# A change to a kernel

A Trainium2 kernel in Tile for eight cores. Each change is traced through the code before it is run; then its result is given, and at the end why.

## The inputs

From the reference program:

~~~python
kernel_name = 'mk_decoder_postln_d1_seqx_r4_b69df2'
~~~

The reference program's inputs, by name, type and shape, before any split over the cores:

~~~text
x: bfloat16 [4, 1024, 256]
ctx_1024: bfloat16 [4, 77, 256]
L0_attn_Wq: bfloat16 [256, 256]
L0_attn_bq: bfloat16 [256]
L0_attn_Wk: bfloat16 [256, 64]
L0_attn_bk: bfloat16 [64]
L0_attn_Wv: bfloat16 [256, 64]
L0_attn_bv: bfloat16 [64]
L0_attn_Wo: bfloat16 [256, 256]
L0_attn_bo: bfloat16 [256]
L0_xattn_Wq: bfloat16 [256, 256]
L0_xattn_bq: bfloat16 [256]
L0_xattn_Wk: bfloat16 [256, 256]
L0_xattn_bk: bfloat16 [256]
L0_xattn_Wv: bfloat16 [256, 256]
L0_xattn_bv: bfloat16 [256]
L0_xattn_Wo: bfloat16 [256, 256]
L0_xattn_bo: bfloat16 [256]
L0_ffn_w1: bfloat16 [1024, 256]
L0_ffn_b1: bfloat16 [1024]
L0_ffn_w2: bfloat16 [256, 1024]
L0_ffn_b2: bfloat16 [256]
~~~

## The kernel

This version passes the check below. Parts that the changes do not touch are left out, as marked.

~~~python
from concourse.libnrt import PhysicalAddress, get_dma_mask_from_physical, logical_to_physical_core_id
import numpy as np
from concourse import mybir, bass
from concourse.masks import make_identity
ALU = mybir.AluOpType
ACT = mybir.ActivationFunctionType
AX = mybir.AxisListType
BF = mybir.dt.bfloat16
F32 = mybir.dt.float32
F16 = mybir.dt.float16
PSUM = bass.MemoryType.PSUM
RG = [list(range(8))]
NK = 77
def input_shard_spec():
    return {
        "x": (("core_a", "core_b"), None, None),
        "ctx_1024": (("core_a", "core_b"), None, None),
    }
def _rope_table():
    inv = (1.0 / 10000.0 ** (np.arange(0, 16, 2, dtype=np.float32) / np.float32(16))).astype(np.float32)
    fr = np.arange(1024, dtype=np.float32)[:, None] * inv[None, :]
    c, s = np.cos(fr).T, np.sin(fr).T
    t = np.concatenate([c, -c, -s, s], 0)
    return np.tile(t, (4, 1)).astype(np.float16)
def _sel():
    d = np.zeros((128, 4, 128), np.float32)
    for g in range(4):
        for rep in range(8):
            for j in range(16):
                d[32 * g + j, g, rep * 16 + j] = 1
                d[32 * g + 16 + j, g, rep * 16 + j] = 1
    return d.reshape(128, 512)
def _selc():
    d = np.zeros((128, 64), np.float32)
    for i in range(128):
        if i % 32 < 16:
            d[i, 16 * (i // 32) + i % 32] = 1
            d[i + 16, 16 * (i // 32) + i % 32] = 1
    return d
def _nblk():
    d = np.zeros((128, 3, 24), np.float32)
    for k in range(3):
        for i in range(128):
            d[i, k, 8 * k + i // 16] = 1
    return d.reshape(128, 72)
def _headmask():
    m = np.zeros((128, 10, 16), np.float32)
    for r in range(16 * NK):
        m[r % 128, r // 128, r // NK] = 1
    return m.reshape(128, 160)
def kernel(tc, ins, outs):
# ... lines 52 to 57 left out
    A = lambda n: ins["L0_attn_" + n]
    X = lambda n: ins["L0_xattn_" + n]
    W = lambda n: ins["L0_ffn_" + n]
# ... lines 61 to 77 left out
    with tc.sbuf_pool(name="const", bufs=1) as cp, \
         tc.tile_pool(name="work", bufs=2) as wk, \
         tc.tile_pool(name="ps", bufs=2, space=PSUM) as ps:
        def T(shape, dt, name, tag=None):
            return cp.tile(shape, dt, name=name, tag=tag or name)
        mp_used = [0]
        def MP(shape, dt, name="m"):
            mp_used[0] += 1
            return ps.tile(shape, dt, name=name, tag="m", bufs=2)
        def SP(shape, dt, name="s"):
            return ps.tile(shape, dt, name=name, tag="s", bufs=2)
        V, S, P, PE = nc.vector, nc.scalar, nc.gpsimd, nc.tensor
# ... lines 90 to 96 left out
        wv_n = T([128, 2, 64], BF, "wv_n")
        wo_n = T([128, 2, 256], BF, "wo_n")
        bq_r = T([1, 256], BF, "bq_r")
        bk_r = T([1, 64], BF, "bk_r")
# ... lines 101 to 107 left out
        xw, xb = {}, {}
        for n in ("Wk", "Wq", "Wv", "Wo"):
            xw[n] = T([128, 2, 256], BF, "x" + n)
        for n in ("bk", "bq", "bv", "bo"):
# ... lines 112 to 146 left out
        dps = ps.tile([128, 512], F32, name="dps", tag="dps", bufs=1)
        def warm(n, k=1):
            for _ in range(k):
                PE.matmul(dps[:, 0:n], lhsT=dz[:, 0:128], rhs=dz[:, 0:n], start=True, stop=True)
        def permute(eng, dst, src, n):
            s = src.rearrange("p (h j two) -> p h j two", j=8, two=2)
            d = dst.rearrange("p (h a j) -> p h a j", a=4, j=8)
            for a, o in ((0, 0), (1, 1), (2, 1), (3, 0)):
                eng.tensor_copy(d[:, :, a, :], s[:, :, :, o])
        ET = mybir.EngineType
        ms = tc.manual_schedule(engines={ET.Activation, ET.PE, ET.DVE, ET.Pool})
        ms.__enter__()
        i0, i1 = offs["id"][0], offs["ha"][1]
        nc.sync.dma_start(out=xs[:, 0:4, :], in_=xv[:, 0:4, :])
# ... lines 161 to 176 left out
        nc.sync.dma_start(out=xw["Wv"][:], in_=kc(X("Wv")))
        nc.sync.dma_start(out=wo_n[:], in_=kc(A("Wo")))
        nc.sync.dma_start(out=xw["Wo"][:], in_=kc(X("Wo")))
        nc.sync.dma_start(out=xb["bv"][:], in_=X("bv")[None, :])
        nc.sync.dma_start(out=xb["bo"][:], in_=X("bo")[None, :])
# ... lines 182 to 184 left out
        V.memset(dz[:], 0.0)
        warm(512, 6)
        pid = nc.partition_id()
        par = nc.snap(pid % 2)
# ... lines 189 to 213 left out
        for eng, a_, o_ in ((V, 0, 0), (S, 1, 1), (V, 3, 0), (S, 2, 1)):
            (eng.copy if eng is S else eng.tensor_copy)(wqv[:, :, a_, :], wqs[:, :, :, o_])
        kps = []
        for hf in range(2):
# ... lines 218 to 221 left out
        bcol_p = ps.tile([128, 8], F32, name="bcol_p", tag="o", bufs=1)
# ... lines 223 to 229 left out
        def q_proj(g2):
            qp = SP([128, 2, 512], F32, "qp")
            qps.append(qp)
            for i in range(2):
                g = 2 * g2 + i
                for c in range(2):
                    PE.matmul(qp[:, i, :], lhsT=wqp[:, c, 128 * g:128 * g + 128], rhs=xT[:, c, par_q], start=(c == 0), stop=(c == 1))
        def q_rope(g):
            V.scalar_tensor_tensor(qcs[:, g, :], qps[g // 2][:, g % 2, :], bcol[:, 1 + g:2 + g], rope[:, par_q], op0=ALU.add, op1=ALU.mult)
        def q_split(eng, g):
            for a_ in range(2):
                eng.tensor_scalar(qz[:, g, a_, :], qcs[:, g, :], haf[:, a_:a_ + 1], None, op0=ALU.mult)
        def k_rep(g, hf):
            krp = MP([128, 512], F32, "krp")
            PE.matmul(krp[:], lhsT=sel[:, g, :], rhs=kcs[:, hf * 512:hf * 512 + 512], start=True, stop=True)
            S.copy(krep[:, g, hf * 512:hf * 512 + 512], krp[:])
        def q_square(g2):
            qsq_p = SP([128, 512], F32, "qsq_p")
            for i in range(2):
                PE.matmul(qsq_p[64 * i:64 * i + 64, :], lhsT=selc, rhs=qcs[:, 2 * g2 + i, :], start=True, stop=True, tile_position=(0, 64 * i))
            S.activation(sq[:, g2, :], qsq_p[:], ACT.Square)
# ... lines 251 to 254 left out
        ksq_p = ps.tile([128, 512], F32, name="ksq_p", tag="o", bufs=1)
# ... lines 256 to 265 left out
        nrm_p = ps.tile([24, 512], F32, name="nrm_p", tag="o", bufs=1)
# ... lines 267 to 287 left out
        V.tensor_copy(mask[:], m2t[:, bass.ds(par, 64, step=2)])
        warm(512, 2)
        cb_p = MP([128, 1], F32, "cb_p")
        PE.matmul(cb_p[:], lhsT=cneg[:], rhs=qk2[:, 4:5], start=True, stop=True)
        cb = T([128, 1], F32, "cb")
        V.tensor_scalar(cb[:], cb_p[:], -70.0, 70.0, op0=ALU.min, op1=ALU.add)
        ms.__exit__(None, None, None)
        ms = tc.manual_schedule(engines={ET.Activation, ET.PE})
        ms.__enter__()
        P.tensor_scalar(vaug[0:1, 7, 3, 31:32], cb[0:1, :], 0.0, 1.0, op0=ALU.mult, op1=ALU.add)
        P.tensor_copy(bvr[:].rearrange("p (g r d) -> p g r d", g=4, r=4),
# ... lines 299 to 307 left out
        def late_krep():
            for g in range(1, 4):
                k_rep(g, 1)
                yield 4
        bvc = T([128, 4], BF, "bvc")
        crow = T([1, 256], BF, "crow")
        crow_b = T([128, 256], F32, "crow_b")
        xcrow = T([1, 256], BF, "xcrow")
        wT = {n: T([128, 2, 256], BF, n + "T") for n in ("Wk", "Wv", "Wo")}
        ctxT = T([128, 2, NK], BF, "ctxT")
        crep = T([128, 2, 16, NK], BF, "crep")
# ... lines 319 to 328 left out
        for t in range(10):
            n = min(128, 1232 - 128 * t)
            hw.append(((128 * t) // NK, (128 * t + n - 1) // NK + 1))
        def const_row(wmat, col0, brow, dst):
            p = MP([1, 256], F32, "crp")
            for c in range(2):
                PE.matmul(p[:], lhsT=bvc[:, col0 + c:col0 + c + 1], rhs=wmat[:, c, :], start=(c == 0), stop=False)
            PE.matmul(p[:], lhsT=ones[0:1, 0:1], rhs=brow[:], start=False, stop=True)
            V.tensor_copy(dst[:], p[:])
        def transpose_w(name):
            tp = MP([128, 2, 256], BF, "tpw")
            for ci in range(2):
                for co in range(2):
                    PE.transpose(tp[:, ci, 128 * co:128 * co + 128], xw[name][:, co, 128 * ci:128 * ci + 128], ident)
            V.tensor_copy(wT[name][:], tp[:])
        def setup_x():
            ctp = MP([128, 2, NK + 1], BF, "ctp")
# ... lines 346 to 360 left out
            for co in range(2):
                for c in range(2):
                    PE.matmul(kxp[:, co, :], lhsT=wT["Wk"][:, c, 128 * co:128 * co + 128], rhs=ctxT[:, c, :], start=(c == 0), stop=(c == 1))
            for co in range(2):
                V.tensor_scalar(kx[:, co, :], kxp[:, co, :], xbk[:, co:co + 1], None, op0=ALU.add)
# ... lines 366 to 422 left out
            for t0 in (0, 4, 7):
                ts = range(t0, (4, 7, 10)[(0, 4, 7).index(t0)])
                vp_ = MP([128, 4, 48], F32, "vp_")
                for t in ts:
                    n = min(128, 1232 - 128 * t)
                    h0, h1 = hw[t]
                    for c in range(2):
                        PE.matmul(vp_[0:n, t - t0, 0:16 * (h1 - h0)], lhsT=crf[:, c, 128 * t:128 * t + n], rhs=wT["Wv"][:, c, 16 * h0:16 * h1], start=(c == 0), stop=(c == 1))
                for t in ts:
                    n = min(128, 1232 - 128 * t)
# ... lines 433 to 437 left out
        def setup_rows():
# ... lines 439 to 443 left out
            yield
            transpose_w("Wo")
            yield
            const_row(wo_n, 0, bo_r, crow)
            yield
            const_row(wT["Wo"], 2, xb["bo"], xcrow)
            yield
            crb = MP([128, 256], F32, "crb")
            PE.matmul(crb[:], lhsT=ones[0:1, 0:128], rhs=crow[:], start=True, stop=True)
            V.tensor_copy(crow_b[:], crb[:])
            yield
            for t in range(4):
                P.tensor_tensor(x_res[:, t, :], x_own[:, t, :], crow_b[:], ALU.add)
        MAGIC = 1536.0
        sw = T([128, 4], F32, "sw")
        wl = T([128, 2], F32, "wl")
        w8 = T([128, 8, 2], F32, "w8")
        wmine = T([128, 512], BF, "wmine")
        wall = T([128, 8, 512], BF, "wall")
        b1c = T([128, 8], F32, "b1c")
        over127 = T([128, 128], F32, "over127")
        P.memset(over127[:], 1.0 / 127.0)
        def quant(eng, dst, src, inv, tmp):
            eng.tensor_scalar(tmp, src, inv, MAGIC, op0=ALU.mult, op1=ALU.add)
            eng.tensor_scalar(dst, tmp, MAGIC, None, op0=ALU.subtract)
        def to_all(dst, src):
            with tc.collective(replica_groups=RG, shared_outs=[dst[:]], sems=1) as cw:
                inc = cw.remote_dma_broadcast_einops(dst[:], src[:], remote_sem=cw.sems[0], repeat="R p f -> S p R f")
                cw.wait_inc(cw.sems[0], inc, acquire=[dst[:]])
        def setup_ffn():
            V.tensor_reduce(wl[:], wsl[:].rearrange("p (a n) -> p a n", a=2), axis=AX.X, op=ALU.max, apply_absolute_value=True)
            V.tensor_scalar(wl[:], wl[:], 1e-6, None, op0=ALU.max)
            to_all(w8, wl)
            b1p = MP([128, 8], BF, "b1p")
            PE.transpose(b1p[:], b1_r[:], ident[0:8, 0:8])
            V.tensor_copy(b1c[:], b1p[:])
            yield 14
            wm = T([128, 2], F32, "wm")
            V.tensor_reduce(wm[:], w8[:].rearrange("p r a -> p a r"), axis=AX.X, op=ALU.max)
            dgw = T([128, 2, 128], F32, "dgw")
            for a in range(2):
                V.tensor_scalar(dgw[:, a, :], identf[:], wm[:, a:a + 1], None, op0=ALU.mult)
            yield 2
            mp = MP([128, 2, 128], F32, "gs_w")
            PE.matmul(mp[:], lhsT=over127[:], rhs=dgw[:], start=True, stop=True)
            V.tensor_reduce(sw[:, 0:2], mp[:], axis=AX.X, op=ALU.max)
            V.reciprocal(sw[:, 2:4], sw[:, 0:2])
            yield
            wq = T([128, 512], BF, "wq", "xs")
            wqt = T([128, 512], F16, "wqt", "xT")
            for a in range(2):
                quant(V, wq[:, 256 * a:256 * a + 256], wsl[:, 256 * a:256 * a + 256], sw[:, 2 + a:3 + a], wqt[:, 256 * a:256 * a + 256])
            yield 2
            tp = MP([128, 512], BF, "tpf")
            for k in range(4):
                PE.transpose(tp[:, 128 * k:128 * k + 128], wq[:, 128 * k:128 * k + 128], ident)
            V.tensor_copy(wmine[:], tp[:])
            to_all(wall, wmine)
        def layer_norm(src, dst, tag, kept=None, fine=False):
            st = wk.tile([128, 6], F32, name="st", tag="st" + tag)
            mv = kept[1] if kept else wk.tile([128, 2], F32, name="mv", tag="mv" + tag)
            V.bn_stats(st[:], src)
            V.bn_aggr(mv[:], st[:])
            ve = kept[2] if kept else wk.tile([128, 2], F32, name="ve", tag="ve" + tag)
            V.tensor_scalar(ve[:, 0:1], mv[:, 1:2], 1e-5, None, op0=ALU.add)
            P.tensor_tensor(ve[:, 1:2], ve[:, 0:1], nhalf[:], ALU.pow)
            yield 2
            if fine:
                yield
            V.tensor_scalar(dst, src, mv[:, 0:1], ve[:, 1:2], op0=ALU.subtract, op1=ALU.mult)
        def transpose_tile(src, dst):
            for _ in transpose_steps(src, dst):
                pass
        def transpose_steps(src, dst):
            tp = MP([128, 2, 128], BF, "ttp")
            for c in range(2):
                PE.transpose(tp[:, c, :], src[:, 128 * c:128 * c + 128], ident)
            yield
            V.tensor_copy(dst, tp[:])
        x_res = T([128, 4, 256], F32, "x_res")
        x1 = T([128, 4, 256], BF, "x1")
        x1T = T([128, 2, 512], BF, "x1T")
        x2 = T([128, 4, 256], BF, "x2")
        x2T = T([128, 2, 512], BF, "x2T")
        xmx = T([128, 5], F32, "xmx")
        P.memset(xmx[:, 4:5], 1e-6)
        kept = (T([128, 256], F32, "r_k"), T([128, 2], F32, "mv_k"), T([128, 2], F32, "ve_k"))
        osb = T([128, 4, 512], BF, "osb")
        rcs = T([128, 8, 16], F32, "rcs")
        def proj_ln(on, w, brow, res, dst, tag, kept=None, fine=False):
            oT = wk.tile([128, 2, 128], BF, name="oT", tag="oT" + tag)
            if fine:
                yield from transpose_steps(on, oT[:])
            else:
                transpose_tile(on, oT[:])
            yield
            yp = MP([128, 256], F32, "yp")
            for c in range(2):
                PE.matmul(yp[:], lhsT=oT[:, c, :], rhs=w[:, c, :], start=(c == 0), stop=(c == 1 and brow is None))
            if brow is not None:
                PE.matmul(yp[:], lhsT=ones[0:1, 0:128], rhs=brow[:], start=False, stop=True)
            if fine:
                yield
            r = kept[0] if kept else wk.tile([128, 256], F32, name="r", tag="r" + tag)
            V.tensor_tensor(r[:], yp[:], res, ALU.add)
            if fine == 2:
                yield
            yield from layer_norm(r[:], dst, tag, kept, fine)
        def post_self(t, fine=False):
            op_ = MP([128, 4, 128], BF, "op_")
            for g in range(4):
                PE.transpose(op_[:, g, :], osb[:, g, 128 * t:128 * t + 128], ident)
            if fine:
                yield
            ov = op_[:].rearrange("p g (h d) -> p (g h) d", d=32)
            sm = wk.tile([128, 16], F32, name="sm", tag="sm")
            V.tensor_scalar(sm[:], ov[:, :, 16], 1e-33, None, op0=ALU.max)
            V.reciprocal(rcs[:, t, :], sm[:])
            on = wk.tile([128, 256], BF, name="on", tag="on")
            V.tensor_tensor(on[:].rearrange("p (h d) -> p h d", d=16), ov[:, :, 0:16], rcs[:, t, :].unsqueeze(2).broadcast_to([128, 16, 16]), ALU.mult)
            yield 2
            yield from proj_ln(on, wo_n, None, x_res[:, t, :], x1[:, t, :], "a", fine=fine)
            yield
            yield from (transpose_steps if fine else whole)(x1[:, t, :], x1T[:, :, 128 * t:128 * t + 128])
        def whole(src, dst):
            transpose_tile(src, dst)
            yield from ()
        flags = []
        fl = T([128, 2], F32, "fl")
        def flag_vec():
            V.tensor_reduce(fl[:, 0:1], rcs[:].rearrange("p t h -> p (t h)"), axis=AX.X, op=ALU.max)
            V.tensor_scalar(fl[:, 0:1], fl[:, 0:1], 1e-31, vmx[:], op0=ALU.mult, op1=ALU.max)
            V.tensor_scalar(fl[:, 1:2], fl[:, 0:1], 1.0, None, op0=ALU.is_gt)
        fli = T([1, 1], mybir.dt.int32, "fli")
        def flag_sum():
            fl_p = MP([1, 1], F32, "fl_p")
            PE.matmul(fl_p[:], lhsT=fl[:, 1:2], rhs=onec[:], start=True, stop=True)
            V.tensor_copy(fli[:], fl_p[:])
        def flag_load():
            flags.append(nc.values_load(fli[0:1, 0:1], min_val=0, max_val=128))
        pxs = {}
        def post_cross(t, fine=False):
            px = pxs[t]
            op_ = SP([128, 16, 17], F32, "xo")
            PE.matmul(op_[:], lhsT=px[:, 0, :], rhs=vblk[:, 0].rearrange("p h d -> p (h d)"), start=True, stop=False, skip_group_check=True)
            for u in range(1, 10):
                h0, h1 = hw[u]
                n = min(128, 1232 - 128 * u)
                PE.matmul(op_[:, h0:h1, :], lhsT=px[0:n, u, :], rhs=vblk[0:n, u, h0:h1, :], start=False, stop=(u == 9), skip_group_check=True)
            if fine:
                yield
            rc = rcs[:, 4 + t, :]
            sm = wk.tile([128, 16], F32, name="sm2", tag="sm2")
            V.tensor_scalar(sm[:], op_[:, :, 16], 1e-33, None, op0=ALU.max)
            V.reciprocal(rc, sm[:])
            if fine and t != 3:
                yield
            on = wk.tile([128, 256], BF, name="on2", tag="on2")
            V.tensor_tensor(on[:].rearrange("p (h d) -> p h d", d=16), op_[:, :, 0:16], rc.unsqueeze(2).broadcast_to([128, 16, 16]), ALU.mult)
            yield 2
            if t == 3:
                tail = proj_ln(on, wT["Wo"], xcrow, x1[:, t, :], x2[:, t, :], "b", kept)
                flag_vec()
                next(tail)
                yield
                flag_sum()
                next(tail)
                flag_load()
                return
            yield from proj_ln(on, wT["Wo"], xcrow, x1[:, t, :], x2[:, t, :], "b", fine=2 if fine else False)
            if fine:
                yield
            V.tensor_reduce(xmx[:, t:t + 1], x2[:, t, :], axis=AX.X, op=ALU.max, apply_absolute_value=True)
            yield
            yield from (transpose_steps if fine else whole)(x2[:, t, :], x2T[:, :, 128 * t:128 * t + 128])
        active = []
        named = {}
        turn = [0]
        def start(name, gen, rank=1):
            named[name] = [gen, turn[0] + 1, rank]
            active.append(named[name])
            active.sort(key=lambda e: e[2])
        def running(name):
            return name in named and named[name] in active
        def drain(name):
            if running(name):
                for _ in named[name][0]:
                    pass
                active.remove(named[name])
        def step(limit, cap=2):
            turn[0] += 1
            mp0 = mp_used[0]
            for ent in [e for e in active if e[1] <= turn[0]][:limit]:
                if mp_used[0] - mp0 >= cap:
                    break
                try:
                    ent[1] = turn[0] + (next(ent[0]) or 1)
                except StopIteration:
                    active.remove(ent)
        class Unit:
            need = ()
            def S(self): pass
            def E(self): pass
            def L(self): pass
        def attn_units(t0, nt, bank_js):
            qa, qb = 128 * t0, 128 * (t0 + nt)
            res = []
            for g in range(4):
                st = {}
                for bi, js in enumerate(bank_js):
                    bank = []
                    for j in js:
                        s = max(qa, 128 * (j // 2) + 64 * (j % 2))
                        bank.append((j, s, qb - s))
                    ncol = sum(n for _, _, n in bank)
                    pts = [None, None]
                    for hp in range(2):
                        u = Unit()
                        d = {}
                        def fS(g=g, hp=hp, bank=bank, d=d):
                            sp = d["sp"] = SP([128, 2, 512], F32, "st")
                            off = 0
                            for (j, s, n) in bank:
                                for h in range(2):
                                    PE.matmul(sp[:, h, off:off + n], lhsT=krep[64 * h:64 * h + 64, g, 128 * j:128 * j + 128],
                                              rhs=qz[64 * h:64 * h + 64, g, hp, s:s + n], start=True, stop=True, tile_position=(64 * h, 0))
                                off += n
                        def fE(hp=hp, bank=bank, d=d, ncol=ncol, pts=pts):
                            pt = wk.tile([128, 2, 512], BF, name="pt", tag="pt", bufs=6)
# ... lines 673 to 678 left out
                            if len(diag) == 2:
                                gap = diag[1] - diag[0]
                                blk = pt[:, :, diag[0]:diag[0] + 2 * gap].rearrange("p h (k x) -> p h k x", k=2)[:, :, :, 0:64]
                                V.tensor_tensor(blk, blk, mask[:].unsqueeze(1).unsqueeze(1).broadcast_to([128, 2, 2, 64]), ALU.mult)
                            else:
                                for d0 in diag:
                                    V.tensor_tensor(pt[:, :, d0:d0 + 64], pt[:, :, d0:d0 + 64], mask[:].unsqueeze(1).broadcast_to([128, 2, 64]), ALU.mult)
                            pts[hp] = pt
                        def fL(g=g, bi=bi, bank=bank, pts=pts, st=st):
                            if bi == 0:
                                st["o"] = ps.tile([128, 128 * nt], F32, name="o", tag="o", bufs=1)
# ... lines 690 to 694 left out
                            for k, (j, s, n, off) in enumerate(sorted(place)):
                                for h in range(4):
                                    PE.matmul(op_[32 * h:32 * h + 32, s - qa:s - qa + n], lhsT=vaug[:, j, g, :],
                                              rhs=pts[h % 2][:, h // 2, off:off + n], start=(bi == 0 and k == 0),
                                              stop=(bi == len(bank_js) - 1 and k == len(bank) - 1),
                                              tile_position=(0, 32 * h), skip_group_check=True)
                            if bi == len(bank_js) - 1:
                                V.tensor_copy(osb[:, g, qa:qb], op_[:])
                                if g == 3 and t0 == 0:
                                    for t in range(t0, t0 + nt):
                                        start(f"post{t}", post_self(t), 0 if t == 3 else 1)
                                        named[f"post{t}"][1] += 3 * (t - t0) - (t == 3)
                        u.S, u.E = fS, fE
                        u.L = fL if hp == 1 else (lambda: None)
                        res.append(u)
            return res
        def cross_units(t):
            res = []
            for u0 in (0, 5):
                un = 5
                u = Unit()
                d = {}
                def fS(u0=u0, un=un, d=d):
                    if u0 == 0:
                        for nm in ("setup_x", "setup_rows", f"post{t}"):
                            drain(nm)
                        pxs[t] = wk.tile([128, 10, 128], BF, name="pxs", tag="pxs")
                    sp = d["sp"] = SP([128, 8, 128], F32, "sx")
                    for k in range(un):
                        for c in range(2):
                            PE.matmul(sp[:, k, :], lhsT=at[:, c, 128 * (u0 + k):128 * (u0 + k) + 128], rhs=x1T[:, c, 128 * t:128 * t + 128], start=(c == 0), stop=(c == 1))
                def fE(u0=u0, un=un, d=d):
                    S.activation(pxs[t][:, u0:u0 + un, :], d["sp"][:, 0:un, :], ACT.Exp, bias=cx[:, 0:1], scale=0.25)
                def fL(u0=u0):
                    if u0 == 5:
                        start(f"pc{t}", post_cross(t))
                u.S, u.E, u.L = fS, fE, fL
                res.append(u)
            return res
        def mix(a, b, at0, every):
            res = []
            b = list(b)
            for i, u in enumerate(a):
                res.append(u)
                if i >= at0 and (i - at0) % every == 0 and b:
                    res.append(b.pop(0))
            return res + b
        c0 = attn_units(0, 3, [[5, 0], [4, 1], [3, 2]])
        c1 = attn_units(3, 1, [[0, 1, 2, 3], [4, 5, 6, 7]])
        units = c0 + mix(c1, cross_units(0) + cross_units(1), 8, 1)
        late_cross = (2,)
        start("late_krep", late_krep(), 0)
        start("setup_x", setup_x(), 0)
        start("setup_rows", setup_rows(), 2)
        LAG = 2
        units[0].S()
        for i in range(len(units) + LAG):
            if i == 4:
                start("setup_ffn", setup_ffn(), 3)
            if i + 1 < len(units):
                units[i + 1].S()
            if i < len(units):
                units[i].E()
            if i >= LAG:
                units[i - LAG].L()
            if i < len(units) + LAG - 2:
                step(3)
            warm(256)
        ms.__exit__(None, None, None)
        ms = tc.manual_schedule(engines={ET.Activation, ET.PE, ET.DVE, ET.Pool})
        ms.__enter__()
        pc_late = []
        def last_tile():
            yield from post_self(3, True)
            us = cross_units(3)
            for u in us:
                u.S()
            for u in us:
                u.E()
            yield
            yield from post_cross(3, True)
        def late(t):
            for u in cross_units(t):
                u.S()
                u.E()
                yield
            yield
            yield from post_cross(t)
        lead, tail_turn = last_tile(), 0
        fill = [[e[0], 0] for e in active] + [[late(t), 0] for t in late_cross]
        while lead or fill:
            tail_turn += 1
            if lead:
                try:
                    with tc.high_priority():
                        next(lead)
                except StopIteration:
                    lead = None
            for ent in [e for e in fill if e[1] <= tail_turn][:1 if lead else 9]:
                try:
                    next(ent[0])
                    ent[1] = tail_turn + 2
                except StopIteration:
                    fill.remove(ent)
            warm(320, 2)
        ms.__exit__(None, None, None)
        flag = flags[0]
        with tc.If(flag > 0):
            flat = lambda ap: ap.rearrange("p a d -> p (a d)")
            vx_p = MP([NK, 256], F32, "vx_p")
            for c in range(2):
                PE.matmul(vx_p[:], lhsT=ctxT[:, c, :], rhs=wT["Wv"][:, c, :], start=(c == 0), stop=(c == 1))
            vx = T([NK, 256], BF, "vx")
            V.tensor_copy(vx[:], vx_p[:])
            kbr = T([1, 1232], BF, "kbr")
            for p4 in range(4):
                kb_p = MP([1, 308], F32, "kb_p")
                for hf in range(2):
                    PE.matmul(kb_p[:], lhsT=xbq[:, hf:hf + 1], rhs=kbf[:, hf, 308 * p4:308 * p4 + 308], start=(hf == 0), stop=(hf == 1))
                V.tensor_copy(kbr[:, 308 * p4:308 * p4 + 308], kb_p[:])
            with tc.For_i(0, 4) as t:
                t128 = t * 128
                mneg = wk.tile([128, 1024], BF, name="mneg", tag="mneg", bufs=1)
                nc.sync.dma_start(out=mneg[:], in_=band_d[:, bass.ds(1024 - t * 256 - par, 1024)])
                onf = T([128, 256], BF, "onf")
                qst = T([128, 128], BF, "qst")
                kst = T([128, 1024], BF, "kst")
                vst = T([128, 8, 32], BF, "vst")
                with tc.For_i(0, 4) as g:
                    V.tensor_copy(qst[:], flat(qcs[:, bass.ds(g, 1), bass.ds(t128, 128)]))
                    V.tensor_copy(kst[:], flat(krep[:, bass.ds(g, 1), :]))
                    V.tensor_copy(vst[:], vaug[:, :, bass.ds(g, 1), :].rearrange("p j a d -> p j (a d)"))
                    for h in range(4):
                        r0 = 32 * h
                        s_ = SP([128, 1024], F32, "s_f")
                        for hf in range(2):
                            PE.matmul(s_[:, 512 * hf:512 * hf + 512], lhsT=qst[r0:r0 + 32, :],
                                      rhs=kst[r0:r0 + 32, 512 * hf:512 * hf + 512], start=True, stop=True, tile_position=(r0, 0))
                        sm_ = wk.tile([128, 1024], F32, name="sm_f", tag="sm_f", bufs=1)
                        V.tensor_tensor(sm_[:], s_[:], mneg[:], ALU.add)
                        nm = wk.tile([128, 2], F32, name="nm_f", tag="nm_f")
                        V.tensor_reduce(nm[:, 0:1], sm_[:], axis=AX.X, op=ALU.max)
                        V.tensor_scalar(nm[:, 1:2], nm[:, 0:1], -0.25, None, op0=ALU.mult)
                        pe_ = wk.tile([128, 8, 128], BF, name="pe_f", tag="pe_f", bufs=1)
                        S.activation(pe_[:].rearrange("p a b -> p (a b)"), sm_[:], ACT.Exp, bias=nm[:, 1:2], scale=0.25)
                        tp = MP([128, 8, 128], BF, "tp_f")
                        for b in range(8):
                            PE.transpose(tp[:, b, :], pe_[:, b, :], ident)
                        pT = wk.tile([128, 8, 128], BF, name="pT_f", tag="pT_f", bufs=1)
                        V.tensor_copy(pT[:], tp[:])
                        of = MP([128, 32], F32, "of")
                        for b in range(8):
                            PE.matmul(of[:], lhsT=pT[:, b, :], rhs=vst[:, b, :], start=(b == 0), stop=(b == 7))
                        rcf = wk.tile([128, 1], F32, name="rc_f", tag="rc_f")
                        V.reciprocal(rcf[:], of[:, 16:17])
                        V.tensor_scalar(onf[:, bass.ds(g * 64 + 16 * h, 16)], of[:, 0:16], rcf[:], None, op0=ALU.mult)
                x1d = flat(x1[:, bass.ds(t, 1), :])
                for _ in proj_ln(onf, wo_n, None, flat(x_res[:, bass.ds(t, 1), :]), x1d, "a"):
                    pass
                transpose_tile(x1d, x1T[:, :, bass.ds(t128, 128)])
                onx = T([128, 256], BF, "onx")
                for p4 in range(4):
                    sx_ = MP([128, 4, NK], F32, "sx_f")
                    sxf = flat(sx_[:])
                    for c in range(2):
                        PE.matmul(sxf, lhsT=x1T[:, c, bass.ds(t128, 128)], rhs=at[:, c, 308 * p4:308 * p4 + 308], start=(c == 0), stop=False)
                    PE.matmul(sxf, lhsT=ones[0:1, 0:128], rhs=kbr[:, 308 * p4:308 * p4 + 308], start=False, stop=True)
                    mx = wk.tile([128, 3, 4], F32, name="mx_f", tag="mx_f")
                    V.tensor_reduce(mx[:, 0, :], sx_[:], axis=AX.X, op=ALU.max)
                    sd = wk.tile([128, 4, NK], F32, name="sd_f", tag="sd_f")
                    V.tensor_tensor(sd[:], sx_[:], mx[:, 0, :].unsqueeze(2).broadcast_to([128, 4, NK]), ALU.subtract)
                    pxf = wk.tile([128, 4, NK], F32, name="px_f", tag="px_f")
# ... lines 867 to 869 left out
                    pn = wk.tile([128, 4, NK], BF, name="pn_f", tag="pn_f")
# ... lines 871 to 874 left out
                    pTx = wk.tile([NK, 4, 128], BF, name="pTx_f", tag="pTx_f")
# ... lines 876 to 879 left out
                    V.tensor_copy(onx[:, 64 * p4:64 * p4 + 64], ox[:])
                x2d = flat(x2[:, bass.ds(t, 1), :])
                for _ in proj_ln(onx, wT["Wo"], xcrow, x1d, x2d, "b", kept):
                    pass
                V.tensor_reduce(xmx[:, bass.ds(t, 1)], x2d, axis=AX.X, op=ALU.max, apply_absolute_value=True)
                transpose_tile(x2d, x2T[:, :, bass.ds(t128, 128)])
        V.tensor_scalar(x2[:, 3, :], kept[0][:], kept[1][:, 0:1], kept[2][:, 1:2], op0=ALU.subtract, op1=ALU.mult)
        V.tensor_reduce(xmx[:, 3:4], x2[:, 3, :], axis=AX.X, op=ALU.max, apply_absolute_value=True)
        xl = T([128, 1], F32, "xl")
        V.tensor_reduce(xl[:], xmx[:], axis=AX.X, op=ALU.max)
        transpose_tile(x2[:, 3, :], x2T[:, :, 384:512])
        x8 = T([128, 8], F32, "x8")
        h8 = T([128, 8], F32, "h8")
# ... lines 893 to 900 left out
        def shared_scale(parts, r, w0, w1):
            m = wk.tile([128, 1], F32, name="gm", tag="gm")
            V.tensor_reduce(m[:], parts, axis=AX.X, op=ALU.max)
            warm(512, w0)
            V.tensor_scalar(dg[:], identf[:], m[:], None, op0=ALU.mult)
            mp = MP([128, 128], F32, "gs_m")
            PE.matmul(mp[:], lhsT=over127[:], rhs=dg[:], start=True, stop=True)
            warm(512, w1)
            V.tensor_reduce(r[:, 0:1], mp[:], axis=AX.X, op=ALU.max)
            V.reciprocal(r[:, 1:2], r[:, 0:1])
        with tc.collective(replica_groups=RG, shared_outs=[x8[:], h8[:]] + [e[:] for e in every], sems=6) as cc:
            man = tc.manual_schedule(engines={mybir.EngineType.PE, mybir.EngineType.Activation, mybir.EngineType.DVE})
            man.__enter__()
            S.activation(gld[:], kept[2][:, 1:2], ACT.Gelu)
            inc = cc.remote_dma_broadcast_einops(x8[:], xl[:], remote_sem=cc.sems[0], repeat="R p f -> S p (R f)")
            cc.wait_inc(cc.sems[0], inc, acquire=[x8[:]])
# ... lines 917 to 919 left out
            xqt = T([128, 1024], F16, "xqt")
            quant(V, xq[:].rearrange("p c n -> p (c n)"), x2T[:].rearrange("p c n -> p (c n)"), sx[:, 1:2], xqt[:])
            ss = T([128, 1], F32, "ss")
            V.tensor_tensor(ss[:], sx[:, 0:1], sw[:, 0:1], ALU.mult)
# ... lines 924 to 928 left out
            for ht in range(8):
                fp = (SP if ht % 4 < 2 else MP)([128, 512], F32, "fp")
                for c in range(2):
                    PE.matmul(fp[:], lhsT=wall[:, ht, 128 * c:128 * c + 128], rhs=xq[:, c, :], start=(c == 0), stop=(c == 1))
                S.activation(hh[:, ht, :], fp[:], ACT.Gelu, bias=b1s[:, ht:ht + 1], scale=ss[:, 0:1])
                V.tensor_reduce(hm8[:, ht:ht + 1], hh[:, ht, :], axis=AX.X, op=ALU.max, apply_absolute_value=True)
            for ht in range(3, 8):
                PE.matmul(dps[:], lhsT=dz[:, 0:128], rhs=hh[:, ht, :], start=True, stop=True)
                warm(512)
            V.tensor_reduce(hl[:], hm8[:], axis=AX.X, op=ALU.max)
            S.activation(sqd[:], sx[:, 0:1], ACT.Sqrt)
# ... lines 940 to 945 left out
            for t in range(4):
                q = T([128, 8, 128], F16, f"hqt{t}", ("hqt0", "hqt1", "qcs", "osb")[t])
                hqt.append(q)
                src = hh[:, :, 128 * t:128 * t + 128]
                if t == 0:
                    V.tensor_scalar(q[:], src, sh[:, 1:2], MAGIC, op0=ALU.mult, op1=ALU.add)
                elif t == 2:
                    P.tensor_scalar(q[:], src, sh[:, 1:2], MAGIC, op0=ALU.mult, op1=ALU.add)
                else:
                    S.activation(q[:], src, ACT.Identity, bias=magic[:], scale=sh[:, 1:2])
            so = T([128, 1], F32, "so")
            V.tensor_tensor(so[:], sh[:, 0:1], sw[:, 1:2], ALU.mult)
# ... lines 958 to 960 left out
            def center(t):
                r = wk.tile([128, 256], F32, name="r3", tag="r3", bufs=4)
                V.scalar_tensor_tensor(r[:], fp2s[t][:], so[:, 0:1], x2[:, t, :], op0=ALU.mult, op1=ALU.add)
                return r
            def moments(r):
                st = wk.tile([128, 6], F32, name="st3", tag="st3", bufs=4)
                mv = wk.tile([128, 2], F32, name="mv3", tag="mv3", bufs=4)
                ve = wk.tile([128, 4], F32, name="ve3", tag="ve3", bufs=4)
                V.bn_stats(st[:], r[:])
                V.bn_aggr(mv[:], st[:])
                S.activation(ve[:, 0:1], mv[:, 1:2], ACT.Sqrt, bias=epsb[:], scale=1.0)
                return mv, ve
            def normed(t, r, mv, ve):
                V.reciprocal(ve[:, 1:2], ve[:, 0:1])
                ot = wk.tile([128, 256], BF, name="ot", tag="ot", bufs=4)
                if t == 3:
                    V.tensor_scalar(ot[:], r[:], mv[:, 0:1], ve[:, 1:2], op0=ALU.subtract, op1=ALU.mult)
                else:
                    V.scalar_tensor_tensor(ve[:, 3:4], mv[:, 0:1], -1.0, ve[:, 1:2], op0=ALU.mult, op1=ALU.mult)
                    S.activation(ot[:], r[:], ACT.Identity, bias=ve[:, 3:4], scale=ve[:, 1:2])
                ots.append(ot)
            for t in range(4):
                if t == 3:
                    r = center(0)
                V.tensor_scalar(hq[:, :, 128 * t:128 * t + 128], hqt[t][:], MAGIC, None, op0=ALU.subtract)
                fp2 = (MP if t % 2 else SP)([128, 256], F32, "fp2")
                fp2s.append(fp2)
                PE.matmul(fp2[:], lhsT=ones[0:1, 0:128], rhs=b2_r[:], start=True, stop=False)
                for ht in range(8):
                    PE.matmul(fp2[:], lhsT=hq[:, ht, 128 * t:128 * t + 128], rhs=wall[:, ht, 256:512], start=False, stop=(ht == 7))
            for t in range(4):
                mv, ve = moments(r)
                rn = center(t + 1) if t < 3 else None
                normed(t, r, mv, ve)
                r = rn
            man.__exit__(None, None, None)
            for arm in tc.SwitchCoreId([mybir.EngineType.Pool], n=512):
                r = arm.logical % 8
                node = [logical_to_physical_core_id(arm.logical - r + q, arm.node_id_4, trn_type="TRN2") for q in range(8)]
# ... lines 1000 to 1007 left out
        for t in range(4):
            (nc.sync if t % 2 == 0 else nc.scalar).dma_start(out=ov[t], in_=every[t][:].rearrange("p (b two) d -> p b (two d)", two=2))
~~~

## The check

Each version is built for the chip and then run in the instruction-level simulator with its race detector on. The run must end, and the outputs must be finite and agree with the reference within bounds. A version can fail by a data race, a semaphore race, a deadlock, NaN or inf, wrong values, a read of memory that it has not written, or a refusal by the build. The simulator fills memory that was never written with NaN and refuses most reads of bytes that still belong to an earlier tile. Tile gives a tile its slot at its first write; tiles of one tag take their slots in the order in which the code first writes them, while other ready work may be reordered; a deadlock over slots is found when the kernel is built.

## Change 1, to the kernel above

~~~diff
--- before.py
+++ after.py
@@ -499,7 +499,8 @@
                 PE.transpose(tp[:, 128 * k:128 * k + 128], wq[:, 128 * k:128 * k + 128], ident)
             V.tensor_copy(wmine[:], tp[:])
             to_all(wall, wmine)
-        def layer_norm(src, dst, tag, kept=None, fine=False):
+        in_tail = [False]
+        def layer_norm(src, dst, tag, kept=None):
             st = wk.tile([128, 6], F32, name="st", tag="st" + tag)
             mv = kept[1] if kept else wk.tile([128, 2], F32, name="mv", tag="mv" + tag)
             V.bn_stats(st[:], src)
@@ -508,7 +509,7 @@
             V.tensor_scalar(ve[:, 0:1], mv[:, 1:2], 1e-5, None, op0=ALU.add)
             P.tensor_tensor(ve[:, 1:2], ve[:, 0:1], nhalf[:], ALU.pow)
             yield 2
-            if fine:
+            if in_tail[0]:
                 yield
             V.tensor_scalar(dst, src, mv[:, 0:1], ve[:, 1:2], op0=ALU.subtract, op1=ALU.mult)
         def transpose_tile(src, dst):
@@ -530,9 +531,9 @@
         kept = (T([128, 256], F32, "r_k"), T([128, 2], F32, "mv_k"), T([128, 2], F32, "ve_k"))
         osb = T([128, 4, 512], BF, "osb")
         rcs = T([128, 8, 16], F32, "rcs")
-        def proj_ln(on, w, brow, res, dst, tag, kept=None, fine=False):
+        def proj_ln(on, w, brow, res, dst, tag, kept=None):
             oT = wk.tile([128, 2, 128], BF, name="oT", tag="oT" + tag)
-            if fine:
+            if in_tail[0]:
                 yield from transpose_steps(on, oT[:])
             else:
                 transpose_tile(on, oT[:])
@@ -542,18 +543,18 @@
                 PE.matmul(yp[:], lhsT=oT[:, c, :], rhs=w[:, c, :], start=(c == 0), stop=(c == 1 and brow is None))
             if brow is not None:
                 PE.matmul(yp[:], lhsT=ones[0:1, 0:128], rhs=brow[:], start=False, stop=True)
-            if fine:
+            if in_tail[0]:
                 yield
             r = kept[0] if kept else wk.tile([128, 256], F32, name="r", tag="r" + tag)
             V.tensor_tensor(r[:], yp[:], res, ALU.add)
-            if fine == 2:
-                yield
-            yield from layer_norm(r[:], dst, tag, kept, fine)
-        def post_self(t, fine=False):
+            if in_tail[0] and tag == "b":
+                yield
+            yield from layer_norm(r[:], dst, tag, kept)
+        def post_self(t):
             op_ = MP([128, 4, 128], BF, "op_")
             for g in range(4):
                 PE.transpose(op_[:, g, :], osb[:, g, 128 * t:128 * t + 128], ident)
-            if fine:
+            if in_tail[0]:
                 yield
             ov = op_[:].rearrange("p g (h d) -> p (g h) d", d=32)
             sm = wk.tile([128, 16], F32, name="sm", tag="sm")
@@ -562,9 +563,9 @@
             on = wk.tile([128, 256], BF, name="on", tag="on")
             V.tensor_tensor(on[:].rearrange("p (h d) -> p h d", d=16), ov[:, :, 0:16], rcs[:, t, :].unsqueeze(2).broadcast_to([128, 16, 16]), ALU.mult)
             yield 2
-            yield from proj_ln(on, wo_n, None, x_res[:, t, :], x1[:, t, :], "a", fine=fine)
-            yield
-            yield from (transpose_steps if fine else whole)(x1[:, t, :], x1T[:, :, 128 * t:128 * t + 128])
+            yield from proj_ln(on, wo_n, None, x_res[:, t, :], x1[:, t, :], "a")
+            yield
+            yield from (transpose_steps if in_tail[0] else whole)(x1[:, t, :], x1T[:, :, 128 * t:128 * t + 128])
         def whole(src, dst):
             transpose_tile(src, dst)
             yield from ()
@@ -582,7 +583,7 @@
         def flag_load():
             flags.append(nc.values_load(fli[0:1, 0:1], min_val=0, max_val=128))
         pxs = {}
-        def post_cross(t, fine=False):
+        def post_cross(t):
             px = pxs[t]
             op_ = SP([128, 16, 17], F32, "xo")
             PE.matmul(op_[:], lhsT=px[:, 0, :], rhs=vblk[:, 0].rearrange("p h d -> p (h d)"), start=True, stop=False, skip_group_check=True)
@@ -590,32 +591,36 @@
                 h0, h1 = hw[u]
                 n = min(128, 1232 - 128 * u)
                 PE.matmul(op_[:, h0:h1, :], lhsT=px[0:n, u, :], rhs=vblk[0:n, u, h0:h1, :], start=False, stop=(u == 9), skip_group_check=True)
-            if fine:
+            if in_tail[0]:
                 yield
             rc = rcs[:, 4 + t, :]
             sm = wk.tile([128, 16], F32, name="sm2", tag="sm2")
             V.tensor_scalar(sm[:], op_[:, :, 16], 1e-33, None, op0=ALU.max)
             V.reciprocal(rc, sm[:])
-            if fine and t != 3:
+            if in_tail[0] and t != 3:
                 yield
             on = wk.tile([128, 256], BF, name="on2", tag="on2")
             V.tensor_tensor(on[:].rearrange("p (h d) -> p h d", d=16), op_[:, :, 0:16], rc.unsqueeze(2).broadcast_to([128, 16, 16]), ALU.mult)
             yield 2
             if t == 3:
                 tail = proj_ln(on, wT["Wo"], xcrow, x1[:, t, :], x2[:, t, :], "b", kept)
+                next(tail)
                 flag_vec()
+                yield
                 next(tail)
-                yield
                 flag_sum()
+                next(tail)
+                yield
+                next(tail)
                 next(tail)
                 flag_load()
                 return
-            yield from proj_ln(on, wT["Wo"], xcrow, x1[:, t, :], x2[:, t, :], "b", fine=2 if fine else False)
-            if fine:
+            yield from proj_ln(on, wT["Wo"], xcrow, x1[:, t, :], x2[:, t, :], "b")
+            if in_tail[0]:
                 yield
             V.tensor_reduce(xmx[:, t:t + 1], x2[:, t, :], axis=AX.X, op=ALU.max, apply_absolute_value=True)
             yield
-            yield from (transpose_steps if fine else whole)(x2[:, t, :], x2T[:, :, 128 * t:128 * t + 128])
+            yield from (transpose_steps if in_tail[0] else whole)(x2[:, t, :], x2T[:, :, 128 * t:128 * t + 128])
         active = []
         named = {}
         turn = [0]
@@ -765,14 +770,14 @@
         ms.__enter__()
         pc_late = []
         def last_tile():
-            yield from post_self(3, True)
+            yield from post_self(3)
             us = cross_units(3)
             for u in us:
                 u.S()
             for u in us:
                 u.E()
             yield
-            yield from post_cross(3, True)
+            yield from post_cross(3)
         def late(t):
             for u in cross_units(t):
                 u.S()
@@ -780,6 +785,10 @@
                 yield
             yield
             yield from post_cross(t)
+        ms.__exit__(None, None, None)
+        ms = tc.manual_schedule(engines={ET.Activation, ET.PE, ET.DVE, ET.Pool})
+        ms.__enter__()
+        in_tail[0] = True
         lead, tail_turn = last_tile(), 0
         fill = [[e[0], 0] for e in active] + [[late(t), 0] for t in late_cross]
         while lead or fill:
@@ -790,13 +799,13 @@
                         next(lead)
                 except StopIteration:
                     lead = None
-            for ent in [e for e in fill if e[1] <= tail_turn][:1 if lead else 9]:
+            for ent in [e for e in fill if e[1] <= tail_turn][:2 if lead else 9]:
                 try:
                     next(ent[0])
-                    ent[1] = tail_turn + 2
+                    ent[1] = tail_turn + 1
                 except StopIteration:
                     fill.remove(ent)
-            warm(320, 2)
+            warm(320)
         ms.__exit__(None, None, None)
         flag = flags[0]
         with tc.If(flag > 0):
~~~

### Trace

1. The diff, hunk by hunk.
 - `in_tail = [False]` is added; `layer_norm` loses `fine` and reads `in_tail[0]` for its extra yield. Tags "st", "mv", "ve".
 - `proj_ln`: split transpose, yield after the `yp` matmuls (tag "m"), and yield after `r` only for tag "b", all by `in_tail[0]`.
 - `post_self`: yield after `op_` (tag "m"); split final transpose.
 - `post_cross`: yields around `xo` (tag "s"); the `t == 3` branch advances `tail` five times instead of two and moves `flag_vec` (reads `rcs`).
 - `last_tile`: drops the `True` arguments.
 - A second exit and enter of `manual_schedule`, then `in_tail[0] = True`.
 - Fill: two entries per turn beside the lead, retry after one turn; `warm(320)` runs once (`dps` only).

2. Does every reader of the flag find it, and with which value? `in_tail` is defined before the generators run. A generator reads it when it executes, so one suspended in the main loop changes mode on resuming. The bodies keep the same instruction order in either mode; only yields are added. Lines inside `tc.If` iterate `proj_ln` to exhaustion, so extra yields lose nothing there.

3. Does the tile-3 `tail` stop in the right place? In tail mode its first five stops are: after the PE transposes (1), after the `oT` copy (2), after the `yp` matmuls (3), after `V.tensor_tensor(r[:], ...)` because the tag is "b" (4), after the `pow` (5). The printed calls are one before `flag_vec`, one before `flag_sum`, one after it, then two after the yield: five. So `kept[0]`, `kept[1]` and `kept[2]` are all written, and the normalisation stays undone. The later `V.tensor_scalar(x2[:, 3, :], kept[0][:], ...)` performs it. Two calls would have left `kept` empty; five closes it.

4. What enters the fill? `units` has 24 + 20 = 44 entries; steps run for i = 0..43, turns 1..44. The L of unit 23 at i = 25 starts post0..post2 at turns 26, 29, 32. At turn 32 post0 and post1 use two "m" tiles, so the cap moves post2 to 33; it ends near 39. The L of unit 35 at i = 37 starts pc0: 38, 40, 41, 43, 44, done. The L of unit 39 at i = 41 starts pc1: 42 (`xo`), 44 (`ttp` and copy), then suspended. `setup_ffn` has five segments, starting at turn 5 and needing about 19 turns without delay. `setup_x` is partly left out, so its use of the cap cannot be counted; on the printed spacing `setup_ffn` has about 20 turns to spare. The fill is then [pc1, late(2)].

5. Tail turns, in the order lead, pc1, late.
 - 1: lead `op_` m1; pc1 `yp` m2; late unit 0 S and E.
 - 2: lead reads m1; pc1 reads m2; late unit 1.
 - 3: lead `ttp` m3; pc1 statistics; late nothing.
 - 4: lead copies m3; late `xo`.
 - 5: lead `yp` m4; pc1 normalises; late writes `rcs[:, 6, :]`.
 - 6: lead reads m4; pc1 reduces `xmx`; late reads `xo` last.
 - 7: lead nothing; pc1 `ttp` m5; late `ttp` m6.
 - 8: lead normalises; pc1 copies m5 and ends; late copies m6.
 - 9: lead `ttp` m7; late `yp` m8.
 - 10: lead copies m7, then S, S, E, E of tile 3; late reads m8.
 - 11: lead `xo`; 12: lead reads it and writes `rcs[:, 7, :]`.
 - 13: lead `ttp` m9, `flag_vec`; late normalises.
 - 14: lead copies m9, `fl_p` m10 written and read, `yp` m11.
 - 15: lead reads m11, `flag_load`, ends; late `ttp` m12. 16: late copies m12.

6. Can tag "m", two slots, form a cycle? A cycle needs a third tile written in the code before the first open tile's read, since PE and DVE keep code order here. Turns 1, 7 and 9 have two open tiles, and both are read in the next turn before any third is written. At 14 the read of m9 precedes m10, and m11 takes a slot already released. No cycle. The one dangerous shape would be an unfinished `setup_ffn` whose tile-using segment lands at turn 1 as an atomic third tile; step 4 makes that unlikely, though not excluded by printed lines alone.

7. Tag "s", two slots. The late `sx` tiles are read by ACT at once in turns 1 and 2. `xo` of tile 2 is open from turn 4 to 6. The lead's two `sx` come at 10 and are read in the same segment; its `xo` is at 11. The suspicion that `xo` meets both `sx` is closed by these turns. Each `sx` is 4096 bytes, two banks; no PSUM shape grew.

8. `wk` tags with two slots. `pxs`: tile 2 reuses tile 0's slot after pc0's matmuls, tile 3 reuses tile 1's after pc1's, both issued earlier. `oTb`: pc1 reads at turn 1, late writes at 8, lead writes at 14. `rb` is used by pc1 at 2 and late at 10, since tile 3 uses `kept`. No third live owner appears.

9. Does `flag_vec` read unwritten bytes? It reduces all of `rcs`: rows 0..2 and 4, 5 come from the main loop, row 3 from turn 2, row 6 from turn 5, row 7 from turn 12; the read is at 13. Even with `setup_ffn`'s at most five segments ahead of it, late would write row 6 before 13. Closed.

10. Data hazards and operands. Late's cross units read `x1T` tile 2 at turn 1; post2 wrote it, and `drain(f"post{t}")` finishes it if still active. `x1T` tile 3 is copied in turn 10 just before its S. The Trainium skill's VectorE page says DRAIN does not secure a same-engine read-after-write without a semaphore; here Tile tracks these tiles and emits the waits, and no raw access is added. No operand, engine or PSUM access form changes. Two groups never share a "m" bank while live, so `first_mm` clearing, as the PSUM page describes, hits no open sum.

11. The extra schedule exit leaves a block with only Python definitions inside. No printed line makes an instruction depend on it; how the builder treats an empty block is not shown.

12. Weighing: no fault follows from the printed lines. The riskiest new access is `yp` of a fill entry held over a yield beside the lead's `op_`; it closes because `V.tensor_tensor(r[:], yp[:], res, ALU.add)` comes in turn 2 with no third "m" tile before it. The remaining risk is a leftover `setup_ffn`, giving a slot deadlock. The forecast is a pass.

Verdict before the run: it passes the check (chance of passing: 82 in 100).

### Result

The version passed the check.

## Why change 1 passed

A near version read memory that it had not written, or went out of bounds:

~~~text
concourse.bass_interp.WorkerFailure: Worker process crashed during simulation: 1 (exit code 1), 2 (exit code 1), 3 (exit code 1), 4 (exit code 1), 5 (exit code 1), 6 (exit code 1), 7 (exit code 1)
Worker 1 raised RuntimeError: Attempt to read data for sbuf tensor rcs_427 (id: 100) accessed memory that's partially uninitialized
(The other workers' errors are in this exception's `raised`, and on stderr.)
~~~

From that version to this one:

~~~diff
--- before.py
+++ after.py
@@ -605,8 +605,12 @@
             if t == 3:
                 tail = proj_ln(on, wT["Wo"], xcrow, x1[:, t, :], x2[:, t, :], "b", kept)
+                next(tail)
                 flag_vec()
+                yield
                 next(tail)
-                yield
                 flag_sum()
+                next(tail)
+                yield
+                next(tail)
                 next(tail)
                 flag_load()
@@ -796,5 +800,5 @@
                 except StopIteration:
                     lead = None
-            for ent in [e for e in fill if e[1] <= tail_turn][:1 if lead else 9]:
+            for ent in [e for e in fill if e[1] <= tail_turn][:2 if lead else 9]:
                 try:
                     next(ent[0])
@@ -802,5 +806,5 @@
                 except StopIteration:
                     fill.remove(ent)
-            warm(320, 2)
+            warm(320)
         ms.__exit__(None, None, None)
         flag = flags[0]
~~~

The easiest break was `flag_vec`, which reduces all of `rcs`, including row 6, written by the fill entry for tile 2.

The near version's `[:1 if lead else 9]` serves one entry a turn. A retry after one turn, `ent[1] = tail_turn + 1`, keeps the first entry always eligible. The remaining `pc1` therefore holds turns 1 to 8. Late tile 2 gets unit 0 at turn 9, unit 1 at 10, an empty turn 11, `xo` at 12 and `V.reciprocal(rc, sm[:])` at 13. The lead runs first in each turn and reaches `flag_vec` at turn 13, so row 6 is unwritten. That matches "rcs_427 ... partially uninitialized"; the message does not name the row, but by the same count every other row is written by turn 12, so it is row 6.

With `[:2 if lead else 9]` both entries run each turn, and row 6 is written at turn 5, eight turns before the read.

The near version's branch also advanced `tail` only twice, stopping after the `oT` copy with `kept` unwritten. Five calls end after the `pow`. That second fault is not what its message names (not run by itself).

The rule, from the code and the message: a write and a read of the same bytes keep trace order, and a `tensor_reduce` over unwritten bytes is refused.

On a chip. No chip run of this version is shown, and a pass in the simulator leaves that open.

The trace in hindsight. The forecast was right. Step 9 decided it: row 6 at turn 5, row 7 at turn 12, read at 13. Recounting `pc1` (turns 1 to 8), the lead and late tile 2 from the yields gives the same turns as step 5, and step 3's five stops match the five `next(tail)` calls. Step 12 ranked a held `yp` as riskiest, although the narrower margin of the near version lay in `rcs`. Step 4 rested partly on left-out `setup_x` lines for whether `setup_ffn` had finished; the pass settles that no slot deadlock followed, and also step 11's doubt about the empty schedule block.

To carry over. When a change alters how many generators a turn serves or how soon one is retried, count the turn at which each row of a shared buffer is written and compare it with the turn of the whole-buffer read. Where added yields split a generator that is advanced by hand, recount the `next` calls.
